# A change to a kernel

A Trainium2 kernel in raw Bass. Each change is traced through the code before it is run; then its result is given, and at the end why.

## The inputs

From the reference program:

~~~python
kernel_name = 'mk_adaln_ffn_d1_seqx_r4_f74301'
_drawn_inputs = setup_inputs
def setup_inputs(seed: int=0):
    np.random.seed(seed)
    _w = jnp.asarray
    def _rec_inputs():
        import jax
        import jax.numpy as jnp
        _rk = jax.random.key(seed)
        x = -1.394e-06 + 0.9999 * jax.random.normal(jax.random.fold_in(_rk, 1), (16, 256, 512), jnp.float32)
        _lenS = 256 - jax.random.randint(jax.random.fold_in(_rk, 7), (16,), 0, max(1, 256 // 4) + 1, jnp.int32)
        _lenS2 = 256 - jax.random.randint(jax.random.fold_in(_rk, 8), (16,), 0, max(1, 256 // 4) + 1, jnp.int32)
        cond_2048 = -0.00499425 + 1.0058 * jax.random.normal(jax.random.fold_in(_rk, 11), (16, 512), jnp.float32)
        return (x, cond_2048)
    x, cond_2048 = _rec_inputs()
    def _L0_cond_setup():
        import jax, jax.numpy as jnp
        import numpy as np
        B, T, D = (16, 128, 512)
        key = jax.random.key(seed)
        k0, k1, k2, k3 = jax.random.split(key, 4)
        scale = 1.0 / np.sqrt(D)
        return {'initial_state': jax.random.normal(k0, (B, D), jnp.float32), 'inputs': jax.random.normal(k1, (B, T, D), jnp.float32), 'W_ih': jax.random.normal(k2, (D, 3 * D), jnp.float32) * scale, 'W_hh': jax.random.normal(k3, (D, 3 * D), jnp.float32) * scale, 'b_ih': jnp.zeros((3 * D,), jnp.float32), 'b_hh': jnp.zeros((3 * D,), jnp.float32)}
    _L0_cond_all = _L0_cond_setup()
    _L0_cond_in = {k: v for k, v in _L0_cond_all.items() if k in ('W_ih', 'W_hh', 'b_ih', 'b_hh')}
    del _L0_cond_all
    def _L0_ffn_setup():
        import jax, jax.numpy as jnp
        import numpy as np
        IN_F, OUT_F = (512, 512)
        N_EXPERTS, RANK, TOP_K = (8, 128, 2)
        key = jax.random.key(seed)
        k_x, k_r, k_a, k_b = jax.random.split(key, 4)
        hidden_states = jax.random.normal(k_x, (4, 1024, IN_F), dtype=jnp.float32)
        router_w = jax.random.normal(k_r, (IN_F, N_EXPERTS), dtype=jnp.float32) * IN_F ** (-0.5)
        Wa = jax.random.normal(k_a, (N_EXPERTS, IN_F, RANK), dtype=jnp.float32) * IN_F ** (-0.5)
        Wb = jax.random.normal(k_b, (N_EXPERTS, RANK, OUT_F), dtype=jnp.float32) * RANK ** (-0.5)
        return {'hidden_states': hidden_states, 'router_w': router_w, 'Wa': Wa, 'Wb': Wb}
    _L0_ffn_all = _L0_ffn_setup()
    _L0_ffn_in = {k: v for k, v in _L0_ffn_all.items() if k in ('router_w', 'Wa', 'Wb')}
    del _L0_ffn_all
    return {'x': x, 'cond_2048': cond_2048, 'L0_cond_W_ih': _L0_cond_in['W_ih'], 'L0_cond_W_hh': _L0_cond_in['W_hh'], 'L0_cond_b_ih': _L0_cond_in['b_ih'], 'L0_cond_b_hh': _L0_cond_in['b_hh'], 'L0_ffn_router_w': _L0_ffn_in['router_w'], 'L0_ffn_Wa': _L0_ffn_in['Wa'], 'L0_ffn_Wb': _L0_ffn_in['Wb']}
def setup_inputs(seed=0):
    import zlib
    import numpy as np
    out = dict(_drawn_inputs(seed))
    spreads = {'L0_cond_b_ih': (0.0, 0.1), 'L0_cond_b_hh': (0.0, 0.1)}
    factors = {}
    for name, (base, spread) in spreads.items():
        noise = np.random.default_rng([zlib.crc32(name.encode()), seed]).standard_normal(out[name].shape)
        drawn = base * np.exp(spread * noise) if base else spread * noise
        out[name] = jnp.asarray(drawn.astype(out[name].dtype))
    for name, factor in factors.items():
        out[name] = (out[name] * factor).astype(out[name].dtype)
    return out
~~~

## The kernel

This version passes the check below. Parts that the changes do not touch are left out, as marked.

~~~python
from contextlib import ExitStack
import concourse.bass as bass
from concourse import mybir
F32 = mybir.dt.float32
F16 = mybir.dt.float16
U32 = mybir.dt.uint32
ALU = mybir.AluOpType
ACT = mybir.ActivationFunctionType
P = 128
PART_SCALE = 128.0
PROD_SCALE = PART_SCALE * PART_SCALE
TERMS = ((0, 0), (0, 1), (1, 0))
NORM_FLOOR = 1e-12
HN, RG, ZG = 0, 1, 2
def wait(eng, sem, value):
    if value > 0:
        eng.wait_ge(sem, value)
def gru_moe_kernel(nc, x, cond, W_ih, W_hh, b_ih, b_hh, router_w, Wa, Wb, out):
    B, T, D = x.shape
    NE, _, R = Wa.shape
    K = D // P
    S = P // B
    NB = T // S
    assert B * 2 == 32 and R == P and D == K * P and K == 4 and NE == S == 8
    x_blocks = x.rearrange("b (n t) d -> n t b d", t=S)
    out_blocks = out.rearrange("b (n t) d -> n t b d", t=S)
    with ExitStack() as ctx:
        def sb(name, shape, dt=F32):
            return ctx.enter_context(nc.sbuf_tensor(name, shape, dt))
        def ps(name, shape):
            return ctx.enter_context(nc.psum_tensor(name, shape, F32))
        def sem(name):
            return ctx.enter_context(nc.semaphore(name))
        HH_STAGES = 2
        whh32 = sb("whh32", [P, HH_STAGES, 3, K, P])
        wih32 = sb("wih32", [P, K, 3, D])
        ih_place = wih32[:, :, :, :].rearrange("p k g n -> p (k g n)")
        hh_place = whh32[:, :, :, :, :].rearrange("p k g j c -> p (k g j c)")
        wb32 = ih_place[:, 0:NE * D].rearrange("p (e n) -> p e n", e=NE)
        wa32 = [place[:, n0:n0 + 2 * NE * R].rearrange("p (k e r) -> p k e r", k=2, e=NE)[:, k, :, :]
                for place, n0 in ((ih_place, NE * D), (hh_place, 0)) for k in range(2)]
# ... lines 42 to 45 left out
        wa = sb("wa", [P, 2, K, NE, R], F16)
        wb = sb("wb", [P, 2, NE, D], F16)
# ... lines 48 to 64 left out
        XIN, XS = 5, 3
        cond_sb = sb("cond_sb", [P, P])
# ... lines 67 to 72 left out
        HB = 3
# ... lines 74 to 102 left out
        acc = sb("acc", [P, D])
        outb = sb("outb", [P, D])
        gates = [ps(f"gates{i}", [P, 4 * P]) for i in range(2)]
        pairs = [ps(f"pairs{i}", [P, 4 * P]) for i in range(2)]
        nbank = ps("nbank", [P, 4 * P])
        ybank = ps("ybank", [P, 4 * P])
        obank = ps("obank", [P, 4 * P])
        rbank = ps("rbank", [P, 4 * P])
        consts_ready = sem("consts_ready")
        cond_loaded = sem("cond_loaded")
        bias_loaded = sem("bias_loaded")
        bias_step = sem("bias_step")
        whh_loaded = [sem(f"whh{k}_loaded") for k in range(K)]
        wih_loaded = [sem(f"wih{k}_loaded") for k in range(K)]
        wa_loaded, wb_loaded, rw_loaded = sem("wa_loaded"), sem("wb_loaded"), sem("rw_loaded")
        hi_split = sem("hi_split")
        weights_split = sem("weights_split")
# ... lines 120 to 127 left out
        seeded = sem("seeded")
        gi_done = sem("gi_done")
        gi_ready = sem("gi_ready")
# ... lines 131 to 133 left out
        z_turned = sem("z_turned")
# ... lines 135 to 143 left out
        both_parts_ready = sem("both_parts_ready")
# ... lines 145 to 157 left out
        ylo_ready = sem("ylo_ready")
        o_done = sem("o_done")
        acc_done = sem("acc_done")
        out_sent = sem("out_sent")
        N_CONST = 18
        SQ_STEPS, TOP_STEPS, RN_STEPS, COMB_STEPS = 2, 2, 2, 4
        DOWN, UP, ADD = S + 4, S + 5, S + 5
        AHEAD = 4
        SPLITS = []
        def split_ih(k):
            for g in range(2):
                src = wih32[:, k, g, :].rearrange("p (j c) -> p j c", j=K)
                parts = [wx[:, p, k, :, g * P:(g + 1) * P] for p in range(2)]
                SPLITS.append((wih_loaded[k], 16, src, parts[0], [(src, parts[0], parts[1])]))
            rows = wih32[:, k, 2, :].rearrange("p (j m c) -> p j m c", m=K, c=32)
            cols = [win[:, p, k, :, :].rearrange("p m (j c) -> p j m c", c=32) for p in range(2)]
            low = [(rows[:, :, m, :], cols[0][:, :, m, :], cols[1][:, :, m, :]) for m in range(K)]
            SPLITS.append((wih_loaded[k], 16, rows, cols[0], low))
        def split_hh(k):
            for g, col in ((0, RG), (1, ZG), (2, HN)):
                src = whh32[:, k % HH_STAGES, g, :, :]
                parts = [whh[:, p, k, :, col * P:(col + 1) * P] for p in range(2)]
                SPLITS.append((whh_loaded[k], 16, src, parts[0], [(src, parts[0], parts[1])]))
        for k in (0, 2, 1, 3):
            split_ih(k)
        N_IH_SPLITS = len(SPLITS)
        split_hh(0)
        split_hh(1)
        GI_AT = len(SPLITS)
        split_hh(2)
        split_hh(3)
        N_GRU_SPLITS = len(SPLITS)
        SPLITS.append((rw_loaded, 16 * K, rw32[:, :, :], rw[:, 0, :, :],
                       [(rw32[:, :, :], rw[:, 0, :, :], rw[:, 1, :, :])]))
        for e in range(0, NE, 2):
            SPLITS.append((wb_loaded, 16, wb32[:, e:e + 2, :], wb[:, 0, e:e + 2, :],
                           [(wb32[:, e:e + 2, :], wb[:, 0, e:e + 2, :], wb[:, 1, e:e + 2, :])]))
        for k in range(K):
            SPLITS.append((wa_loaded, 16 * K * K, wa32[k], wa[:, 0, k, :, :],
                           [(wa32[k], wa[:, 0, k, :, :], wa[:, 1, k, :, :])]))
        def splits_before(n):
            return sum(len(SPLITS[i][4]) for i in range(n))
        LATE_SPLITS = [[N_GRU_SPLITS + n for n in ns] for ns in ([], [0], [1], [2], [3], [4, 5], [6], [7, 8])]
        X_AT = 6
        def past(n):
            return n // S % HB
        block = ctx.enter_context(nc.Block())
        @block.sync
        def _(sp):
            def load_x(b):
                wait(sp, acc_done, (b - XIN) * NE + 1)
                sp.dma_start(xin[:, b % XIN, :], x_blocks[b]).then_inc(xin_loaded[b % 2], 16)
            def turn_x(b):
                sp.wait_ge(xlo_ready, b + 1)
                wait(sp, pair_done, S // 2 * (b - XS + 1))
                wait(sp, gi_done, K * (b - XS + 1))
                for part in range(2):
                    sp.dma_start_transpose(xs[:, b % XS, part, :, :], xh[:, b % 2, part, :]).then_inc(x_turned[b % 2], 16)
            def store(f):
                sp.wait_ge(acc_done, (f + 1) * NE)
                sp.dma_start(out_blocks[f], outb[:, :]).then_inc(out_sent, 16)
            def load_ih(k):
                sp.dma_start(wih32[:, k, :, :].rearrange("p g n -> p (g n)"), W_ih[k * P:(k + 1) * P, :]
                             ).then_inc(wih_loaded[k], 16)
            def load_hh(k):
                if k >= HH_STAGES:
                    sp.wait_ge(weights_split, splits_before(N_IH_SPLITS + 3 * (k - HH_STAGES + 1)))
                sp.dma_start(whh32[:, k % HH_STAGES, :, :, :].rearrange("p g j c -> p (g j c)"),
                             W_hh.rearrange("(j k c) n -> k j c n", j=K, k=K)[k]).then_inc(whh_loaded[k], 16)
            load_x(0)
            load_x(1)
            load_ih(0)
            load_ih(1)
            sp.wait_ge(consts_ready, 2)
            for j in range(K):
                for tile, vector in ((bias_h, b_hh), (bias_i, b_ih)):
                    sp.dma_start(tile[32 * j:32 * j + 2, :, :],
                                 vector.rearrange("(o g j c) -> j o g c", o=1, g=3, j=K)[j].broadcast_to([2, 3, P])
                                 ).then_inc(bias_loaded, 16)
                n0 = 2 * D + j * P
                sp.dma_start(bias_n[32 * j:32 * j + K, :], b_ih[n0:n0 + P].rearrange("(m c) -> m c", c=32)
                             ).then_inc(bias_loaded, 16)
                sp.dma_start(cond_sb[32 * j:32 * j + B, :], cond[:, j * P:(j + 1) * P]).then_inc(cond_loaded, 16)
            turn_x(0)
            turn_x(1)
            load_x(2)
            load_hh(1)
            load_x(3)
            for k in range(K):
                sp.dma_start(rw32[:, k, :], router_w.rearrange("(j k c) e -> k j c e", j=K, k=K)[k]
                             ).then_inc(rw_loaded, 16)
            load_hh(2)
            load_hh(3)
            turn_x(2)
            sp.wait_ge(weights_split, splits_before(N_GRU_SPLITS))
            sp.dma_start(wb32, Wb.rearrange("e r n -> r e n")).then_inc(wb_loaded, 16)
            for k in range(K):
                for j in range(K):
                    d0 = j * P + k * 32
                    sp.dma_start(wa32[k][32 * j:32 * j + 32, :, :],
                                 Wa[:, d0:d0 + 32, :].rearrange("e p r -> p e r")).then_inc(wa_loaded, 16)
            for i in range(NB + 2):
                if i >= 2:
# ... lines 261 to 263 left out
                if i + 3 < NB:
                    turn_x(i + 3)
            sp.wait_ge(out_sent, 16 * NB)
        @block.gpsimd
        def _(pool):
            nc.gpsimd.memset(cond_sb[:, :], 0.0).then_inc(consts_ready, 1)
            nc.gpsimd.memset(bias_h[:, :, :], 0.0)
            nc.gpsimd.memset(bias_i[:, :, :], 0.0)
# ... lines 272 to 280 left out
            nc.gpsimd.memset(step_rows[:, 1:2], 1.0).then_inc(consts_ready, 1)
            pool.wait_ge(consts_ready, 10)
            for j in range(K):
                own = slice(32 * j, 32 * j + B)
                nc.gpsimd.memset(low_row[32 * j:32 * j + 1, :], 0.0)
                nc.gpsimd.memset(step_rows[own, 0:1], 1.0).then_inc(consts_ready, 1)
                nc.gpsimd.memset(step_rows[own, 1:2], 0.0).then_inc(consts_ready, 1)
            def split_x(b):
                pool.wait_ge(xhi_ready, b + 1)
                pool.wait_ge(x_scaled, b - 2)
                pool.wait_ge(both_parts_ready, 2 * ((b - 3) * S + X_AT + 3))
                nc.gpsimd.tensor_tensor(xh[:, b % 2, 1, :], x128[:, :], xh[:, b % 2, 0, :], ALU.subtract
                                        ).then_inc(xlo_ready, 1)
            def add_squares(f):
                pool.wait_ge(sq_ready, f + 1)
                nc.gpsimd.tensor_tensor(sq2[:, :], sq[:, 0:2 * P], sq[:, 2 * P:4 * P], ALU.add).then_inc(sq_step, 1)
                pool.wait_ge(sq_step, f * SQ_STEPS + 1)
                wait(pool, ssum_done, f)
                nc.gpsimd.tensor_tensor(sqs[:, :], sq2[:, 0:P], sq2[:, P:2 * P], ALU.add).then_inc(sq_step, 1)
            def invert_norm(f):
                r0, most = f * RN_STEPS, NORM_FLOOR * PROD_SCALE
                pool.wait_ge(ssum_read, f + 1)
                nc.gpsimd.tensor_scalar(normf[:, :], ssum[:, :], PROD_SCALE, most * most, ALU.mult, ALU.max
                                        ).then_inc(rnorm_step, 1)
                pool.wait_ge(rnorm_step, r0 + 1)
                wait(pool, wt_ready, f)
                nc.gpsimd.tensor_tensor(rnorm[:, :], normf[:, :], root_pow[:, :], ALU.pow).then_inc(rnorm_step, 1)
            def gaps(f):
                pool.wait_ge(top_step, f * TOP_STEPS + 1)
                wait(pool, wt_ready, f)
                nc.gpsimd.tensor_tensor(gap[:, 0:1], top[:, 0:1], top[:, 1:2], ALU.subtract).then_inc(gap_ready, 1)
                nc.gpsimd.tensor_tensor(gap[:, 1:2], top[:, 1:2], top[:, 0:1], ALU.subtract).then_inc(gap_ready, 1)
                pool.wait_ge(top_step, (f + 1) * TOP_STEPS)
                nc.gpsimd.tensor_copy(top_no[:, :], top_at[:, :]).then_inc(gap_ready, 1)
            def combine(f):
# ... lines 316 to 320 left out
                for t in range(2):
                    nc.gpsimd.tensor_scalar(pick[:, t, :], expert_no[:, :], top_no[:, t:t + 1], wts[:, t:t + 1],
                                            ALU.is_equal, ALU.mult).then_inc(comb_step, 1)
                pool.wait_ge(comb_step, c0 + 3)
                wait(pool, acc_done, f * NE)
                nc.gpsimd.tensor_tensor(comb[:, :], pick[:, 0, :], pick[:, 1, :], ALU.add).then_inc(comb_step, 1)
            if NB > 3:
# ... lines 328 to 334 left out
                    split_x(f + 4)
        @block.scalar
        def _(act):
            for k in (2, 3):
                act.dma_start(wih32[:, k, :, :].rearrange("p g n -> p (g n)"), W_ih[k * P:(k + 1) * P, :]
                              ).then_inc(wih_loaded[k], 16)
            act.dma_start(whh32[:, 0, :, :, :].rearrange("p g j c -> p (g j c)"),
                          W_hh.rearrange("(j k c) n -> k j c n", j=K, k=K)[0]).then_inc(whh_loaded[0], 16)
            def split_weights(n):
                loaded, count, src, hi, _ = SPLITS[n]
                act.wait_ge(loaded, count)
                nc.scalar.activation(hi, src, ACT.Copy, scale=PART_SCALE).then_inc(hi_split, 1)
            def split_x(b):
                act.wait_ge(xin_loaded[b % 2], 16 * (b // 2 + 1))
                wait(act, x_turned[b % 2], 32 * (b // 2))
                nc.scalar.activation(xh[:, b % 2, 0, :], xin[:, b % XIN, :], ACT.Copy, scale=PART_SCALE
                                     ).then_inc(xhi_ready, 1)
            def scale_x(b):
                wait(act, xlo_ready, b)
                nc.scalar.activation(x128[:, :], xin[:, b % XIN, :], ACT.Copy, scale=PART_SCALE).then_inc(x_scaled, 1)
            def seed(n):
                q = n % 2
                act.wait_ge(pair_done, n // 2 + 1)
                wait(act, z_turned, n - 1)
                nc.scalar.activation(gates[n % 2][:, 0:3 * P], pairs[n // 2 % 2][:, 0:3 * P], ACT.Copy,
                                     scale=step_rows[:, q:q + 1]).then_inc(seeded, 1)
            def add_gi_bias(b, m):
                act.wait_ge(gi_done, K * b + m + 1)
                nc.scalar.activation(gi_n[:, b % 2, m, :], nbank[:, 0:P], ACT.Identity,
                                     bias=bias_n_scaled[:, m:m + 1]).then_inc(gi_ready, 1)
            def copy_high(n):
                act.wait_ge(hhi_ready, n + 2)
                nc.scalar.activation(hparts[:, past(n), :, n % S, 0:B], st[:, :, 0:B], ACT.Copy
                                     ).then_inc(both_parts_ready, 1)
            def gru_step(n):
                act.wait_ge(rh_summed, n + 1)
                nc.scalar.activation(rr[:, :], pre[:, RG, :, :].rearrange("p k b -> p (k b)"), ACT.Sigmoid,
                                     scale=1 / PROD_SCALE).then_inc(r_ready, 1)
                act.wait_ge(z_summed, n + 1)
                zpre = pre[:, ZG, :, :].rearrange("p k b -> p (k b)")
                nc.scalar.activation(zz[:, :, :].rearrange("p k b -> p (k b)"), zpre, ACT.Sigmoid,
                                     scale=1 / PROD_SCALE).then_inc(z_ready, 1)
                nc.scalar.activation(omz[:, :], zpre, ACT.Sigmoid, scale=-1 / PROD_SCALE)
                act.wait_ge(npre_ready, n + 1)
                nc.scalar.activation(nn[:, :], npre[:, :, :].rearrange("p k b -> p (k b)"), ACT.Tanh,
                                     scale=1 / PROD_SCALE).then_inc(n_ready, 1)
            def square(f):
                wait(act, sq_step, (f - 1) * SQ_STEPS + 1)
                act.wait_ge(h_ready, (f + 1) * S + 1)
                nc.scalar.activation(sq[:, :], hist[:, f % HB, :, :, :].rearrange("p k s b -> p (k s b)"), ACT.Square
                                     ).then_inc(sq_ready, 1)
            def gather_states(f, part):
                act.wait_ge(both_parts_ready, 2 * ((f + 1) * S + 1))
                wait(act, logits_done, f)
                nc.scalar.activation(hf[:, part, :, :].rearrange("p k (s b) -> p (k s) b", b=B),
                                     hparts[:, f % HB, :, :, part * B:(part + 1) * B].rearrange(
                                         "p k s b -> p (k s) b"), ACT.Copy).then_inc(hf_ready, 1)
            def read_norm(f):
                act.wait_ge(ssum_done, f + 1)
                nc.scalar.activation(ssum[:, :], rbank[:, NE:NE + 1], ACT.Copy).then_inc(ssum_read, 1)
            def weigh(f):
                act.wait_ge(rnorm_step, (f + 1) * RN_STEPS)
                act.wait_ge(gap_ready, 3 * f + 2)
                wait(act, comb_step, f * COMB_STEPS)
                nc.scalar.activation(wt[:, :], gap[:, :], ACT.Sigmoid, scale=rnorm[:, :]).then_inc(wt_ready, 1)
            def split_y(m):
                act.wait_ge(y_done, m + 1)
                wait(act, o_done, m - 1)
                nc.scalar.activation(y[:, m % 2, 0, :], ybank[:, 0:P], ACT.Copy, scale=1 / PART_SCALE
                                     ).then_inc(yhi_ready, 1)
            def beside(n):
                i, s = n // S, n % S
                if 0 <= n - DOWN < T:
                    split_y(n - DOWN)
                if n + 2 < T:
                    seed(n + 2)
                if s == 0 and 1 <= i <= NB:
                    square(i - 1)
                if s in (1, 2) and 1 <= i <= NB:
                    gather_states(i - 1, s - 1)
                if s == 4 and 1 <= i <= NB:
                    weigh(i - 1)
                if s % 2 and i + 1 < NB:
                    add_gi_bias(i + 1, s // 2)
                if s == 1 and 1 <= i <= NB:
                    read_norm(i - 1)
                if s == X_AT and i + 3 < NB:
                    split_x(i + 3)
                if s == X_AT + 1 and i + 3 < NB:
                    scale_x(i + 3)
                if i == 0:
                    for w in LATE_SPLITS[s]:
                        split_weights(w)
            act.wait_ge(consts_ready, 4)
            nc.scalar.activation(table_use[:, :], ones[:, :], ACT.Sigmoid)
            split_x(0)
            split_x(1)
            for n in range(N_GRU_SPLITS):
                if n == GI_AT:
                    act.wait_ge(bias_step, 2)
                    for m in range(K):
                        add_gi_bias(0, m)
                split_weights(n)
            split_x(2)
            copy_high(-1)
            act.wait_ge(consts_ready, N_CONST)
            act.wait_ge(primed, 2)
            seed(0)
            seed(1)
            for n in range(T):
                gru_step(n)
                copy_high(n)
                beside(n)
            for n in range(T, T + ADD):
                beside(n)
        @block.vector
        def _(dve):
            def split_x(b):
                dve.wait_ge(xhi_ready, b + 1)
                nc.vector.scalar_tensor_tensor(out=xh[:, b % 2, 1, :], in0=xin[:, b % XIN, :], scalar=PART_SCALE,
                                               in1=xh[:, b % 2, 0, :], op0=ALU.mult, op1=ALU.subtract
                                               ).then_inc(xlo_ready, 1)
            def split_weights(n):
                dve.wait_ge(hi_split, n + 1)
                for src, hi, lo in SPLITS[n][4]:
                    nc.vector.scalar_tensor_tensor(out=lo, in0=src, scalar=PART_SCALE, in1=hi, op0=ALU.mult,
                                                   op1=ALU.subtract).then_inc(weights_split, 1)
            def prepare_bias():
                dve.wait_ge(bias_loaded, 16 * 3 * K)
                nc.vector.transpose(bias_n_turned[:, :], bias_n[:, :]).then_inc(bias_step, 1)
                dve.wait_ge(bias_step, 1)
                nc.vector.tensor_scalar(bias_n_scaled[:, :], bias_n_turned[:, 0:K], PROD_SCALE, None, ALU.mult
                                        ).then_inc(bias_step, 1)
                nc.vector.tensor_tensor(bias_s[:, RG:ZG + 1, :], bias_h[:, 0:2, :], bias_i[:, 0:2, :], ALU.add
                                        ).then_inc(bias_step, 1)
                nc.vector.tensor_copy(bias_s[:, HN, :], bias_h[:, 2, :]).then_inc(bias_step, 1)
                dve.wait_ge(bias_step, 4)
                nc.vector.tensor_scalar(bias_hi[:, :, :], bias_s[:, :, :], PART_SCALE, None, ALU.mult
                                        ).then_inc(bias_step, 1)
                dve.wait_ge(bias_step, 5)
                dve.wait_ge(consts_ready, N_CONST)
                nc.vector.tensor_scalar(bias_own[:, :, :], bias_hi[:, :, :], low_row[:, :], None, ALU.mult
                                        ).then_inc(bias_step, 1)
                dve.wait_ge(bias_step, 6)
                nc.vector.scalar_tensor_tensor(out=bias_row[:, :, :].rearrange("p g c -> p (g c)"),
                                               in0=bias_s[:, :, :].rearrange("p g c -> p (g c)"), scalar=PART_SCALE,
                                               in1=bias_own[:, :, :].rearrange("p g c -> p (g c)"),
                                               op0=ALU.mult, op1=ALU.subtract).then_inc(bias_step, 1)
            def high_low(n):
                dve.wait_ge(h_ready, n + 2)
                nc.vector.tensor_tensor(hparts[:, past(n), :, n % S, B:2 * B], hist[:, past(n), :, n % S, :],
                                        st[:, :, 0:B], ALU.subtract).then_inc(both_parts_ready, 1)
            def prepare_state():
                dve.wait_ge(cond_loaded, 16 * K)
                nc.vector.transpose(cond_t[:, :, :].rearrange("p k c -> p (k c)"), cond_sb[:, :]).then_inc(cond_turned, 1)
                dve.wait_ge(cond_turned, 1)
                nc.vector.tensor_scalar(hist[:, past(-1), :, S - 1, :], cond_t[:, :, 0:B], PART_SCALE, None, ALU.mult
                                        ).then_inc(h_ready, 1)
                dve.wait_ge(h_ready, 1)
                dve.wait_ge(primed, 2)
                nc.vector.tensor_copy(st[:, :, 0:B], hist[:, past(-1), :, S - 1, :]).then_inc(hhi_ready, 1)
                dve.wait_ge(hhi_ready, 1)
                high_low(-1)
            def gru_step(n):
                g = gates[n % 2]
                dve.wait_ge(gates_done, n + 1)
                nc.vector.transpose(tr[:, 0:2 * K, :].rearrange("p k c -> p (k c)"), g[:, 0:2 * P]
                                    ).then_inc(rh_turned, 1)
                dve.wait_ge(rh_turned, n + 1)
                nc.vector.tensor_tensor(pre[:, 0:2, :, :].rearrange("p g k b -> p (g k) b"), tr[:, 0:2 * K, 0:B],
                                        tr[:, 0:2 * K, B:2 * B], ALU.add).then_inc(rh_summed, 1)
                nc.vector.transpose(tr[:, 2 * K:3 * K, :].rearrange("p k c -> p (k c)"), g[:, 2 * P:3 * P]
                                    ).then_inc(z_turned, 1)
                dve.wait_ge(z_turned, n + 1)
                nc.vector.tensor_tensor(pre[:, ZG, :, :], tr[:, 2 * K:3 * K, 0:B], tr[:, 2 * K:3 * K, B:2 * B],
                                        ALU.add).then_inc(z_summed, 1)
                dve.wait_ge(r_ready, n + 1)
                nc.vector.tensor_tensor(rhn[:, :, :].rearrange("p k b -> p (k b)"), rr[:, :],
                                        pre[:, HN, :, :].rearrange("p k b -> p (k b)"), ALU.mult).then_inc(rhn_ready, 1)
                if n % S == 0:
                    dve.wait_ge(gi_ready, K * (n // S + 1))
                dve.wait_ge(rhn_ready, n + 1)
                nc.vector.tensor_tensor(npre[:, :, :], rhn[:, :, :], gi_n[:, n // S % 2, :, n % S * B:(n % S + 1) * B],
                                        ALU.add).then_inc(npre_ready, 1)
                dve.wait_ge(z_ready, n + 1)
                nc.vector.tensor_tensor(v[:, :, :], zz[:, :, :], hist[:, past(n - 1), :, (n - 1) % S, :], ALU.mult)
                dve.wait_ge(n_ready, n + 1)
                nc.vector.scalar_tensor_tensor(out=u[:, :], in0=nn[:, :], scalar=PART_SCALE, in1=omz[:, :],
                                               op0=ALU.mult, op1=ALU.mult).then_inc(u_ready, 1)
                dve.wait_ge(u_ready, n + 1)
                uu = u[:, :].rearrange("p (k b) -> p k b", b=B)
                nc.vector.tensor_tensor(st[:, :, 0:B], uu, v[:, :, :], ALU.add).then_inc(hhi_ready, 1)
                nc.vector.tensor_tensor(hist[:, past(n), :, n % S, :], uu, v[:, :, :], ALU.add).then_inc(h_ready, 1)
                high_low(n)
            def rank_experts(f):
                dve.wait_ge(logits_done, f + 1)
                wait(dve, gap_ready, 3 * f)
                nc.vector.max(top[:, :], rbank[:, 0:NE]).then_inc(top_step, 1)
                dve.wait_ge(top_step, f * TOP_STEPS + 1)
                nc.vector.max_index(top_at[:, :], top[:, :], rbank[:, 0:NE]).then_inc(top_step, 1)
            def split_y(m):
                dve.wait_ge(yhi_ready, m + 1)
                nc.vector.scalar_tensor_tensor(out=y[:, m % 2, 1, :], in0=ybank[:, 0:P], scalar=1 / PART_SCALE,
                                               in1=y[:, m % 2, 0, :], op0=ALU.mult, op1=ALU.subtract
                                               ).then_inc(ylo_ready, 1)
            def add_expert(m):
                f, e = m // NE, m % NE
                dve.wait_ge(o_done, m + 1)
                if e == 0:
                    dve.wait_ge(comb_step, (f + 1) * COMB_STEPS)
                if e == NE - 1:
                    wait(dve, out_sent, 16 * f)
                wait(dve, acc_done, m)
                nc.vector.scalar_tensor_tensor(out=(outb if e == NE - 1 else acc)[:, :], in0=obank[:, :],
                                               scalar=comb[:, e:e + 1],
                                               in1=(xin[:, f % XIN, :] if e == 0 else acc[:, :]),
                                               op0=ALU.mult, op1=ALU.add).then_inc(acc_done, 1)
            def beside(n):
                i, s = n // S, n % S
                if 0 <= n - ADD < T:
                    add_expert(n - ADD)
                if 0 <= n - DOWN < T:
                    split_y(n - DOWN)
                if s == 3 and 1 <= i <= NB:
                    rank_experts(i - 1)
                if i == 0:
                    for w in LATE_SPLITS[s]:
                        split_weights(w)
            split_x(0)
            split_x(1)
            prepare_bias()
            for n in range(N_GRU_SPLITS):
                if n == N_IH_SPLITS:
                    prepare_state()
                split_weights(n)
            split_x(2)
            for n in range(T):
                gru_step(n)
                beside(n)
            for n in range(T, T + ADD):
                beside(n)
        @block.tensor
        def _(pe):
            def turned(b, k, part):
                return xs[:, b % XS, part, k, :]
            def pair_part(p, half):
                bank, b, t0 = pairs[p % 2], 2 * p // S, 2 * p % S * B
                if half == 0:
                    wait(pe, seeded, 2 * (p - 1))
                    for j in range(K):
                        rows = slice(32 * j, 32 * j + 2)
                        nc.tensor.matmul(bank[32 * j:32 * j + 32, 0:3 * P], scale_rows[rows, :],
                                         bias_row[rows, :, :].rearrange("p g c -> p (g c)"), start=True, stop=False,
                                         skip_group_check=True, tile_position=(32 * j, 32 * j))
                    pe.wait_ge(x_turned[b % 2], 32 * (b // 2 + 1))
                for k in (2 * half, 2 * half + 1):
                    for ph, pw in TERMS:
                        for j in range(K):
                            mm = nc.tensor.matmul(bank[32 * j:32 * j + 32, P:3 * P], turned(b, k, ph)[:, t0:t0 + 2 * B],
                                                  wx[:, pw, k, j, :], start=False, stop=(k == K - 1),
                                                  skip_group_check=True)
                if half:
                    mm.then_inc(pair_done, 1)
# ... lines 598 to 607 left out
            def state_part(n):
# ... lines 609 to 617 left out
                for k in range(K):
                    for j in range(K):
                        mm = nc.tensor.matmul(g[32 * j:32 * j + 32, 0:3 * P], prior[:, k, :], whh[:, 0, k, j, :],
                                              start=False, stop=(k == K - 1), skip_group_check=True)
                mm.then_inc(gates_done, 1)
            def logits(f):
                pe.wait_ge(hf_ready, 2 * (f + 1))
                wait(pe, top_step, f * TOP_STEPS)
                pe.wait_ge(ssum_read, f + 1)
                n = 0
                for k in range(K):
                    for ph, pw in TERMS:
                        mm = nc.tensor.matmul(rbank[:, 0:NE], hf[:, ph, k, :], rw[:, pw, k, :], start=(n == 0),
                                              stop=(n == 3 * K - 1), skip_group_check=True)
                        n += 1
                mm.then_inc(logits_done, 1)
            def sum_squares(f):
                pe.wait_ge(sq_step, (f + 1) * SQ_STEPS)
                wait(pe, top_step, f * TOP_STEPS)
                nc.tensor.matmul(rbank[:, NE:NE + 1], sqs[:, :], ones[:, :], start=True, stop=True,
                                 skip_group_check=True).then_inc(ssum_done, 1)
            def expert_down(m):
                f, e = m // NE, m % NE
                wait(pe, ylo_ready, m)
                if e == 0:
                    pe.wait_ge(both_parts_ready, 2 * ((f + 1) * S + 1))
                n = 0
                for k in range(K):
                    for ph, pw in TERMS:
                        mm = nc.tensor.matmul(ybank[:, 0:P], wa[:, pw, k, e, :],
                                              hparts[:, f % HB, k, :, ph * B:(ph + 1) * B],
                                              start=(n == 0), stop=(n == 3 * K - 1))
                        n += 1
                mm.then_inc(y_done, 1)
            def expert_up(m):
                pe.wait_ge(ylo_ready, m + 1)
                wait(pe, acc_done, m)
                for n, (ph, pw) in enumerate(TERMS):
                    mm = nc.tensor.matmul(obank[:, :], y[:, m % 2, ph, :], wb[:, pw, m % NE, :],
                                          start=(n == 0), stop=(n == 2))
                mm.then_inc(o_done, 1)
            def beside(n):
                i, s = n // S, n % S
                if 0 <= n - DOWN < T:
                    expert_down(n - DOWN)
                if i + 1 < NB:
                    n_part(i + 1, s // 2, s % 2)
                if 0 <= n - UP < T:
                    expert_up(n - UP)
                if n + AHEAD < T:
                    pair_part((n + AHEAD) // 2, n % 2)
                if s == 1 and 1 <= i <= NB:
                    sum_squares(i - 1)
                if s == 3 and 1 <= i <= NB:
                    logits(i - 1)
            pe.wait_ge(consts_ready, N_CONST)
            zeros = st[:, :, :].rearrange("p k c -> p (k c)")
            for g in gates:
                for c in range(3):
                    mm = nc.tensor.matmul(g[:, c * P:(c + 1) * P], zeros, zeros, start=(c == 0), stop=(c == 2),
                                          skip_group_check=True)
                mm.then_inc(primed, 1)
            pe.wait_ge(bias_step, 7)
            pe.wait_ge(weights_split, splits_before(N_IH_SPLITS))
            for m in range(K):
                n_part(0, m, 0)
                n_part(0, m, 1)
            for p in range(AHEAD // 2):
                pair_part(p, 0)
                pair_part(p, 1)
            pe.wait_ge(weights_split, splits_before(N_GRU_SPLITS))
            for n in range(T):
                if n == S:
                    pe.wait_ge(weights_split, splits_before(len(SPLITS)))
                state_part(n)
                beside(n)
            for n in range(T, T + ADD):
                beside(n)
_INS = ['x', 'cond_2048', 'L0_cond_W_ih', 'L0_cond_W_hh', 'L0_cond_b_ih', 'L0_cond_b_hh', 'L0_ffn_router_w',
        'L0_ffn_Wa', 'L0_ffn_Wb']
def kernel(**inputs):
    import numpy as np
    import concourse.bacc as bacc
    from concourse.bass_utils import run_bass_kernel_spmd
    nc = bacc.Bacc("TRN2", target_bir_lowering=False, num_devices=1)
    arrays, args = {}, []
    for name in _INS:
        a = np.ascontiguousarray(inputs[name])
        arrays[f"in_{name}"] = a
        args.append(nc.dram_tensor(f"in_{name}", a.shape, mybir.dt.from_np(a.dtype), kind="ExternalInput").ap())
    shape = inputs['x'].shape
    args.append(nc.dram_tensor("out_0", shape, F32, kind="ExternalOutput").ap())
    gru_moe_kernel(nc, *args)
    return run_bass_kernel_spmd(nc, [arrays], core_ids=[0]).results[0]["out_0"]
~~~

## The check

Each version is built for the chip and then run in the instruction-level simulator with its race detector on. The run must end, and the outputs must be finite and agree with the reference within bounds. A version can fail by a data race, a semaphore race, a deadlock, NaN or inf, wrong values, a read of memory that it has not written, or a refusal by the build. The simulator fills memory that was never written with NaN and refuses most reads of bytes that still belong to an earlier tile.

## Change 1, to the kernel above

~~~diff
--- before.py
+++ after.py
@@ -21,6 +21,8 @@
     K = D // P
     S = P // B
     NB = T // S
+    DOWN, UP, ADD = S + 4, S + 5, S + 5
+    AHEAD = 4
     assert B * 2 == 32 and R == P and D == K * P and K == 4 and NE == S == 8
     x_blocks = x.rearrange("b (n t) d -> n t b d", t=S)
     out_blocks = out.rearrange("b (n t) d -> n t b d", t=S)
@@ -31,8 +33,7 @@
             return ctx.enter_context(nc.psum_tensor(name, shape, F32))
         def sem(name):
             return ctx.enter_context(nc.semaphore(name))
-        HH_STAGES = 2
-        whh32 = sb("whh32", [P, HH_STAGES, 3, K, P])
+        whh32 = sb("whh32", [P, K, 3, K, P])
         wih32 = sb("wih32", [P, K, 3, D])
         ih_place = wih32[:, :, :, :].rearrange("p k g n -> p (k g n)")
         hh_place = whh32[:, :, :, :, :].rearrange("p k g j c -> p (k g j c)")
@@ -108,6 +109,12 @@
         ybank = ps("ybank", [P, 4 * P])
         obank = ps("obank", [P, 4 * P])
         rbank = ps("rbank", [P, 4 * P])
+        LAST = T - DOWN
+        last_y, last_o = [ybank, nbank], [obank] + pairs + gates
+        def y_at(m):
+            return ybank if m < LAST else last_y[(m - LAST) % 2]
+        def o_at(m):
+            return obank if m < LAST else last_o[(m - LAST) % len(last_o)]
         consts_ready = sem("consts_ready")
         cond_loaded = sem("cond_loaded")
         bias_loaded = sem("bias_loaded")
@@ -161,8 +168,6 @@
         out_sent = sem("out_sent")
         N_CONST = 18
         SQ_STEPS, TOP_STEPS, RN_STEPS, COMB_STEPS = 2, 2, 2, 4
-        DOWN, UP, ADD = S + 4, S + 5, S + 5
-        AHEAD = 4
         SPLITS = []
         def split_ih(k):
             for g in range(2):
@@ -175,29 +180,28 @@
             SPLITS.append((wih_loaded[k], 16, rows, cols[0], low))
         def split_hh(k):
             for g, col in ((0, RG), (1, ZG), (2, HN)):
-                src = whh32[:, k % HH_STAGES, g, :, :]
+                src = whh32[:, k, g, :, :]
                 parts = [whh[:, p, k, :, col * P:(col + 1) * P] for p in range(2)]
                 SPLITS.append((whh_loaded[k], 16, src, parts[0], [(src, parts[0], parts[1])]))
         for k in (0, 2, 1, 3):
             split_ih(k)
         N_IH_SPLITS = len(SPLITS)
-        split_hh(0)
-        split_hh(1)
-        GI_AT = len(SPLITS)
-        split_hh(2)
-        split_hh(3)
+        for k in (0, 1, 2, 3):
+            split_hh(k)
         N_GRU_SPLITS = len(SPLITS)
         SPLITS.append((rw_loaded, 16 * K, rw32[:, :, :], rw[:, 0, :, :],
                        [(rw32[:, :, :], rw[:, 0, :, :], rw[:, 1, :, :])]))
-        for e in range(0, NE, 2):
-            SPLITS.append((wb_loaded, 16, wb32[:, e:e + 2, :], wb[:, 0, e:e + 2, :],
-                           [(wb32[:, e:e + 2, :], wb[:, 0, e:e + 2, :], wb[:, 1, e:e + 2, :])]))
-        for k in range(K):
-            SPLITS.append((wa_loaded, 16 * K * K, wa32[k], wa[:, 0, k, :, :],
-                           [(wa32[k], wa[:, 0, k, :, :], wa[:, 1, k, :, :])]))
+        for half in range(2):
+            for e in range(half * NE // 2, (half + 1) * NE // 2):
+                SPLITS.append((wb_loaded, 16, wb32[:, e, :], wb[:, 0, e, :], [(wb32[:, e, :], wb[:, 0, e, :], wb[:, 1, e, :])]))
+            for k in range(K):
+                src = wa32[k][:, half * NE // 2:(half + 1) * NE // 2, :]
+                parts = [wa[:, p, k, half * NE // 2:(half + 1) * NE // 2, :] for p in range(2)]
+                SPLITS.append((wa_loaded, 16 * K * K, src, parts[0], [(src, parts[0], parts[1])]))
         def splits_before(n):
             return sum(len(SPLITS[i][4]) for i in range(n))
-        LATE_SPLITS = [[N_GRU_SPLITS + n for n in ns] for ns in ([], [0], [1], [2], [3], [4, 5], [6], [7, 8])]
+        LATE_SPLITS = [[N_GRU_SPLITS + n for n in ns] for ns in (
+            [], [], [], [0, 1], [2, 3], [4], [5, 6], [7, 8], [9, 10], [11, 12], [13, 14], [15, 16])]
         X_AT = 6
         def past(n):
             return n // S % HB
@@ -220,16 +224,14 @@
                 sp.dma_start(wih32[:, k, :, :].rearrange("p g n -> p (g n)"), W_ih[k * P:(k + 1) * P, :]
                              ).then_inc(wih_loaded[k], 16)
             def load_hh(k):
-                if k >= HH_STAGES:
-                    sp.wait_ge(weights_split, splits_before(N_IH_SPLITS + 3 * (k - HH_STAGES + 1)))
-                sp.dma_start(whh32[:, k % HH_STAGES, :, :, :].rearrange("p g j c -> p (g j c)"),
+                sp.dma_start(whh32[:, k, :, :, :].rearrange("p g j c -> p (g j c)"),
                              W_hh.rearrange("(j k c) n -> k j c n", j=K, k=K)[k]).then_inc(whh_loaded[k], 16)
             load_x(0)
-            load_x(1)
             load_ih(0)
             load_ih(1)
             sp.wait_ge(consts_ready, 2)
             for j in range(K):
+                sp.dma_start(cond_sb[32 * j:32 * j + B, :], cond[:, j * P:(j + 1) * P]).then_inc(cond_loaded, 16)
                 for tile, vector in ((bias_h, b_hh), (bias_i, b_ih)):
                     sp.dma_start(tile[32 * j:32 * j + 2, :, :],
                                  vector.rearrange("(o g j c) -> j o g c", o=1, g=3, j=K)[j].broadcast_to([2, 3, P])
@@ -237,20 +239,20 @@
                 n0 = 2 * D + j * P
                 sp.dma_start(bias_n[32 * j:32 * j + K, :], b_ih[n0:n0 + P].rearrange("(m c) -> m c", c=32)
                              ).then_inc(bias_loaded, 16)
-                sp.dma_start(cond_sb[32 * j:32 * j + B, :], cond[:, j * P:(j + 1) * P]).then_inc(cond_loaded, 16)
             turn_x(0)
-            turn_x(1)
-            load_x(2)
-            load_hh(1)
-            load_x(3)
+            load_x(1)
+            load_hh(2)
+            load_hh(3)
             for k in range(K):
                 sp.dma_start(rw32[:, k, :], router_w.rearrange("(j k c) e -> k j c e", j=K, k=K)[k]
                              ).then_inc(rw_loaded, 16)
-            load_hh(2)
-            load_hh(3)
+            load_x(2)
+            turn_x(1)
+            load_x(3)
+            sp.wait_ge(weights_split, splits_before(N_IH_SPLITS))
+            sp.dma_start(wb32, Wb.rearrange("e r n -> r e n")).then_inc(wb_loaded, 16)
             turn_x(2)
             sp.wait_ge(weights_split, splits_before(N_GRU_SPLITS))
-            sp.dma_start(wb32, Wb.rearrange("e r n -> r e n")).then_inc(wb_loaded, 16)
             for k in range(K):
                 for j in range(K):
                     d0 = j * P + k * 32
@@ -293,6 +295,8 @@
                                         ).then_inc(xlo_ready, 1)
             def add_squares(f):
                 pool.wait_ge(sq_ready, f + 1)
+                if f + 1 < NB:
+                    pool.wait_ge(both_parts_ready, 2 * ((f + 1) * S + 3))
                 nc.gpsimd.tensor_tensor(sq2[:, :], sq[:, 0:2 * P], sq[:, 2 * P:4 * P], ALU.add).then_inc(sq_step, 1)
                 pool.wait_ge(sq_step, f * SQ_STEPS + 1)
                 wait(pool, ssum_done, f)
@@ -338,8 +342,9 @@
             for k in (2, 3):
                 act.dma_start(wih32[:, k, :, :].rearrange("p g n -> p (g n)"), W_ih[k * P:(k + 1) * P, :]
                               ).then_inc(wih_loaded[k], 16)
-            act.dma_start(whh32[:, 0, :, :, :].rearrange("p g j c -> p (g j c)"),
-                          W_hh.rearrange("(j k c) n -> k j c n", j=K, k=K)[0]).then_inc(whh_loaded[0], 16)
+            for k in (0, 1):
+                act.dma_start(whh32[:, k, :, :, :].rearrange("p g j c -> p (g j c)"),
+                              W_hh.rearrange("(j k c) n -> k j c n", j=K, k=K)[k]).then_inc(whh_loaded[k], 16)
             def split_weights(n):
                 loaded, count, src, hi, _ = SPLITS[n]
                 act.wait_ge(loaded, count)
@@ -400,7 +405,7 @@
             def split_y(m):
                 act.wait_ge(y_done, m + 1)
                 wait(act, o_done, m - 1)
-                nc.scalar.activation(y[:, m % 2, 0, :], ybank[:, 0:P], ACT.Copy, scale=1 / PART_SCALE
+                nc.scalar.activation(y[:, m % 2, 0, :], y_at(m)[:, 0:P], ACT.Copy, scale=1 / PART_SCALE
                                      ).then_inc(yhi_ready, 1)
             def beside(n):
                 i, s = n // S, n % S
@@ -416,37 +421,46 @@
                     weigh(i - 1)
                 if s % 2 and i + 1 < NB:
                     add_gi_bias(i + 1, s // 2)
-                if s == 1 and 1 <= i <= NB:
+                if s == 2 and 1 <= i <= NB:
                     read_norm(i - 1)
                 if s == X_AT and i + 3 < NB:
                     split_x(i + 3)
-                if s == X_AT + 1 and i + 3 < NB:
                     scale_x(i + 3)
-                if i == 0:
-                    for w in LATE_SPLITS[s]:
+                if n < len(LATE_SPLITS):
+                    for w in LATE_SPLITS[n]:
                         split_weights(w)
+            def last_experts():
+                square(NB - 1)
+                for m in range(LAST, T):
+                    split_y(m)
+                    if m in (LAST, LAST + 1):
+                        gather_states(NB - 1, m - LAST)
+                    if m == LAST + 2:
+                        read_norm(NB - 1)
+                    if m == LAST + 4:
+                        weigh(NB - 1)
             act.wait_ge(consts_ready, 4)
             nc.scalar.activation(table_use[:, :], ones[:, :], ACT.Sigmoid)
             split_x(0)
-            split_x(1)
             for n in range(N_GRU_SPLITS):
-                if n == GI_AT:
+                if n == N_IH_SPLITS:
+                    split_x(1)
+                if n == N_IH_SPLITS + 3:
                     act.wait_ge(bias_step, 2)
                     for m in range(K):
                         add_gi_bias(0, m)
                 split_weights(n)
-            split_x(2)
             copy_high(-1)
             act.wait_ge(consts_ready, N_CONST)
             act.wait_ge(primed, 2)
             seed(0)
             seed(1)
+            split_x(2)
             for n in range(T):
                 gru_step(n)
                 copy_high(n)
                 beside(n)
-            for n in range(T, T + ADD):
-                beside(n)
+            last_experts()
         @block.vector
         def _(dve):
             def split_x(b):
@@ -534,7 +548,7 @@
                 nc.vector.max_index(top_at[:, :], top[:, :], rbank[:, 0:NE]).then_inc(top_step, 1)
             def split_y(m):
                 dve.wait_ge(yhi_ready, m + 1)
-                nc.vector.scalar_tensor_tensor(out=y[:, m % 2, 1, :], in0=ybank[:, 0:P], scalar=1 / PART_SCALE,
+                nc.vector.scalar_tensor_tensor(out=y[:, m % 2, 1, :], in0=y_at(m)[:, 0:P], scalar=1 / PART_SCALE,
                                                in1=y[:, m % 2, 0, :], op0=ALU.mult, op1=ALU.subtract
                                                ).then_inc(ylo_ready, 1)
             def add_expert(m):
@@ -545,7 +559,7 @@
                 if e == NE - 1:
                     wait(dve, out_sent, 16 * f)
                 wait(dve, acc_done, m)
-                nc.vector.scalar_tensor_tensor(out=(outb if e == NE - 1 else acc)[:, :], in0=obank[:, :],
+                nc.vector.scalar_tensor_tensor(out=(outb if e == NE - 1 else acc)[:, :], in0=o_at(m)[:, :],
                                                scalar=comb[:, e:e + 1],
                                                in1=(xin[:, f % XIN, :] if e == 0 else acc[:, :]),
                                                op0=ALU.mult, op1=ALU.add).then_inc(acc_done, 1)
@@ -557,22 +571,29 @@
                     split_y(n - DOWN)
                 if s == 3 and 1 <= i <= NB:
                     rank_experts(i - 1)
-                if i == 0:
-                    for w in LATE_SPLITS[s]:
+                if n < len(LATE_SPLITS):
+                    for w in LATE_SPLITS[n]:
                         split_weights(w)
+            def last_experts():
+                for m in range(LAST, T):
+                    split_y(m)
+                    add_expert(m - 1)
+                    if m == LAST + 3:
+                        rank_experts(NB - 1)
+                add_expert(T - 1)
             split_x(0)
-            split_x(1)
-            prepare_bias()
             for n in range(N_GRU_SPLITS):
                 if n == N_IH_SPLITS:
+                    prepare_bias()
+                    split_x(1)
                     prepare_state()
                 split_weights(n)
-            split_x(2)
             for n in range(T):
                 gru_step(n)
                 beside(n)
-            for n in range(T, T + ADD):
-                beside(n)
+                if n == 0:
+                    split_x(2)
+            last_experts()
         @block.tensor
         def _(pe):
             def turned(b, k, part):
@@ -638,22 +659,30 @@
                                  skip_group_check=True).then_inc(ssum_done, 1)
             def expert_down(m):
                 f, e = m // NE, m % NE
-                wait(pe, ylo_ready, m)
+                wait(pe, ylo_ready, m if m <= LAST else m - 1)
+                if m == LAST + 1:
+                    pe.wait_ge(gi_ready, K * NB)
                 if e == 0:
                     pe.wait_ge(both_parts_ready, 2 * ((f + 1) * S + 1))
                 n = 0
                 for k in range(K):
                     for ph, pw in TERMS:
-                        mm = nc.tensor.matmul(ybank[:, 0:P], wa[:, pw, k, e, :],
+                        mm = nc.tensor.matmul(y_at(m)[:, 0:P], wa[:, pw, k, e, :],
                                               hparts[:, f % HB, k, :, ph * B:(ph + 1) * B],
                                               start=(n == 0), stop=(n == 3 * K - 1))
                         n += 1
                 mm.then_inc(y_done, 1)
             def expert_up(m):
                 pe.wait_ge(ylo_ready, m + 1)
-                wait(pe, acc_done, m)
+                if m <= LAST:
+                    wait(pe, acc_done, m)
+                elif m < LAST + len(last_o):
+                    pe.wait_ge(seeded, T)
+                    pe.wait_ge(z_turned, T)
+                else:
+                    pe.wait_ge(acc_done, m - len(last_o) + 1)
                 for n, (ph, pw) in enumerate(TERMS):
-                    mm = nc.tensor.matmul(obank[:, :], y[:, m % 2, ph, :], wb[:, pw, m % NE, :],
+                    mm = nc.tensor.matmul(o_at(m)[:, :], y[:, m % 2, ph, :], wb[:, pw, m % NE, :],
                                           start=(n == 0), stop=(n == 2))
                 mm.then_inc(o_done, 1)
             def beside(n):
@@ -666,10 +695,20 @@
                     expert_up(n - UP)
                 if n + AHEAD < T:
                     pair_part((n + AHEAD) // 2, n % 2)
-                if s == 1 and 1 <= i <= NB:
+                if s == 2 and 1 <= i <= NB:
                     sum_squares(i - 1)
                 if s == 3 and 1 <= i <= NB:
                     logits(i - 1)
+            def last_experts():
+                expert_down(LAST)
+                expert_down(LAST + 1)
+                for m in range(LAST - 1, T):
+                    expert_up(m)
+                    if m + 3 < T:
+                        expert_down(m + 3)
+                    if m == LAST + 1:
+                        sum_squares(NB - 1)
+                        logits(NB - 1)
             pe.wait_ge(consts_ready, N_CONST)
             zeros = st[:, :, :].rearrange("p k c -> p (k c)")
             for g in gates:
@@ -687,12 +726,11 @@
                 pair_part(p, 1)
             pe.wait_ge(weights_split, splits_before(N_GRU_SPLITS))
             for n in range(T):
-                if n == S:
+                if n == DOWN:
                     pe.wait_ge(weights_split, splits_before(len(SPLITS)))
                 state_part(n)
                 beside(n)
-            for n in range(T, T + ADD):
-                beside(n)
+            last_experts()
 _INS = ['x', 'cond_2048', 'L0_cond_W_ih', 'L0_cond_W_hh', 'L0_cond_b_ih', 'L0_cond_b_hh', 'L0_ffn_router_w',
         'L0_ffn_Wa', 'L0_ffn_Wb']
 def kernel(**inputs):
~~~

### Trace

1. Hunks in order.
   - DOWN, UP, ADD and AHEAD move up (12, 13, 13, 4).
   - `whh32` goes from 2 to 4 slots.
   - LAST = 244, with `y_at` and `o_at` spreading late work over ybank/nbank and obank/pairs/gates.
   - `split_hh` uses slot k, and GI_AT is gone.
   - Late splits are cut into 17 entries, scheduled over n = 0..11.
   - SP loads are reordered: the `load_hh` wait is gone, and wb moves before `turn_x(2)`.
   - Pool `add_squares` gains a wait on both_parts_ready.
   - ACT issues hh 0 and 1. `read_norm` moves to s=2, `scale_x` to s=6, and `split_x(1)` and `split_x(2)` move.
   - ACT, DVE and PE get `last_experts` tails.
   - `sum_squares` moves to s=2, and the PE wait for all splits moves from n=8 to n=12.

2. Space. `whh32` grows by 2·3·128·4·... = 12288 B, to 24576 B per partition. The visible large buffers are whh32 and wih32 at 49152, wa and wb at 32768, wx, win and whh at about 49152, xin at 10240, and xs, xh and x128 at about 12288. hist and hparts add 12288, acc and outb 4096, gi_n 4096, and biases and small tiles perhaps 16000. That is near 190 KB against about 212992 B. Some declarations are left out, but the margin looks like tens of KB.

3. Staging aliases. `wb32` covers elements 0..4095 of wih32, which are slots 0, 1 and part of 2. Its DMA follows `wait_ge(weights_split, splits_before(N_IH_SPLITS))`. Each k gives 1+1+4 low writes, so the count is 24. The first 12 entries are all ih, and each DVE low split waits on `hi_split`, so ACT's reads are finished too. `wa32[0..1]` (4096..6143) lie in slots 2 and 3, and `wa32[2..3]` lie in whh32 slots 0 and 1. Their DMAs wait for 24+12 = 36. No reader is left behind. The dropped `load_hh` wait guarded slot reuse, and each k now has its own slot.

4. Split coverage. Offset 0 is rw, 1–4 wb, 5–8 wa, 9–12 wb and 13–16 wa. The schedule names 0..16 once each, ending at n=11, and the order matches `hi_split, n + 1`. `expert_down(0)` runs at n=12, after the moved PE wait. But does `logits(0)` at n=11 read rw before that wait? The rw splits run in `beside(3)`. `logits` waits for hf_ready 2 from ACT, whose gather waited for both_parts_ready 18. That count includes DVE's increment of step 7, issued after its rw low split, and ACT's hi split precedes its own gather. The Trainium skill (PSUM page) calls both queues strict FIFO, so rw is complete.

5. Startup cycle. SP runs load_x(0), the ih loads, biases and turn_x(0) (xlo_ready 1 from the first DVE op), then x1, hh2, hh3, rw, x2 and turn_x(1). ACT's `split_x(1)` sits at entry 12 and needs x1, which SP issues after turn_x(0) only. DVE runs `prepare_bias`, then `split_x(1)`, then `prepare_state`, which needs primed 2. PE primes before its waits. `add_gi_bias(0,m)` at entry 15 needs PE `n_part`, which needs bias_step 7, weights_split 24 and x turned. All of these come from work ahead of it. PE then waits for 36, and all hh loads precede any SP wait on `turn_x(2)`.

6. Does `turn_x(2)` lock up? It needs xlo_ready 3, which comes from DVE after step 0. Step 0 needs only the hh splits and the seeds. ACT's `split_x(2)` follows `seed(1)` and needs x2, already issued, and x_turned[0] 32. wa loads come after `turn_x(2)`, and the first wa split is at n=6. There is no cycle.

7. Shared counts. `load_x(2)` raises xin_loaded[0] from 16, and `split_x(0)` waits for 16. SP passed turn_x(0) first, so ACT had already used that wait. `load_x(3)` likewise follows `turn_x(1)`. DVE's third xlo_ready increment comes before Pool's first, since Pool's `split_x(3)` waits for both_parts_ready 18. The sources cannot mix.

8. `scale_x(b)` at s=6 waits for xlo_ready b. For b=3 that is DVE's `split_x(2)`. For a middle b=10 (n=62), Pool's `split_x(9)` needs step 55 and combine(5), whose acc_done 40 arrives at n=52. Both are earlier.

9. `add_squares(f)` waits for 2·(8(f+1)+3), the sum after step 8(f+1)+1. ACT's increment for the following step needs that step's DVE hhi_ready, and DVE's needs that step's r_ready, which ACT issues after its own increment for the step before, so no other mix reaches it early. PE's `sum_squares(f)` is at step 8(f+1)+2, after the step waited for. At f=31 the guard skips it, which matters because the total stops at 514. On PE the norm at s=2 still precedes logits at s=3. ACT `read_norm` at s=2 sits behind no later event, and `weigh` at s=4 gets rnorm in time.

10. Tail, y banks. The main loop ends with down 243, up 242 and add 242. `expert_down(244)` waits for ylo_ready 244, so ybank is free. 245 takes nbank with ylo_ready 244 and gi_ready 128, the final nbank read. 246 waits for 245, meaning 244 was read by ACT and then DVE. 247 waits for 246. Each bank is drained before its next writer. y slot reuse is held by ACT's `o_done, m - 1`.

11. Tail, o banks. 243 and 244 use obank with acc_done 243 and 244. 245 and 246 use pairs, and 247 and 248 use gates, after seeded 256 and z_turned 256. The last seed reads pairs and writes gates, and the z transpose is the last gates reader. 249 returns to obank with acc_done 245, exactly add(244). 250 needs 246, which frees pairs[0], and 255 needs 251. `o_at` agrees in PE and DVE. The new groups open with start=True and overwrite full banks, so old has_written bits do not matter.

12. Tail deadlock. PE reaches up(245) and down(248) (ylo_ready 247, with DVE split 246 needing only up(244)), then sum_squares and logits. logits needs ssum_read 32, from ACT after split_y(246), whose y_done 247 and o_done 245 are already issued. hf_ready 64 comes after split_y(245). Pool's add_squares(31) needs combine(30), with acc_done 240 and weigh(30) at n=252 both past. DVE's add(246) waits for up(246), which follows logits, and no logits input needs add(246). rank(31) comes at iteration 247. ACT's weigh(31) follows split_y(248) and waits on Pool gaps, fed by rank. DVE split_y(249) waits for weigh, then add(248) waits for comb_step 128, whose acc_done 248 came in iteration 248. This closes.

13. Output side. add(247) waits for out_sent 480 and add(255) for 496, both from stores whose acc_done counts are already reached. DVE makes add(243)..add(255) once each, so acc_done reaches 256.

14. Left out: `combine`, `n_part` and `state_part` in part, the Pool loop and some SP loop lines. The group check on `expert_up` in pairs, whose earlier groups used `skip_group_check=True`, is not shown either; the Trainium skill does not say how it acts.

15. Weighing. No printed access lacks an order, and every wait has its producer ahead of it. The riskiest new access is PE's write to pairs and gates from m=245, closed by `pe.wait_ge(seeded, T)` and `pe.wait_ge(z_turned, T)`. The forecast is a pass, with residual doubt over space and the group check.

Verdict before the run: it passes the check (chance of passing: 86 in 100).

### Result

The version passed the check. It also gave the right result on a Trainium2 chip.

## Why change 1 passed

A near version failed with a semaphore race:

~~~text
SemaphoreRace: Activation (I-1379) waits for semaphore $118 xin1_loaded >= 16, which can be met by SP (I-75) (incremented it to 16) and also by SP (I-83) (incremented it to 32): on hardware the wait may pass after either.
~~~

From that version to this one:

~~~diff
--- before.py
+++ after.py
@@ -248,6 +248,6 @@
                              ).then_inc(rw_loaded, 16)
             load_x(2)
+            turn_x(1)
             load_x(3)
-            turn_x(1)
             sp.wait_ge(weights_split, splits_before(N_IH_SPLITS))
             sp.dma_start(wb32, Wb.rearrange("e r n -> r e n")).then_inc(wb_loaded, 16)
~~~

The tightest spot is the reordered loads on SP. Blocks 1 and 3 share `xin_loaded[1]`, and ACT's `split_x(1)`, now placed after the twelve ih entries, waits for 16 on it.

The line that keeps this right is `turn_x(1)` ahead of `load_x(3)`. It waits for xlo_ready 2, which comes from DVE's `split_x(1)`. That in turn waits for xhi_ready 2, from ACT's activation after its own wait has passed. So the increment to 32 is issued only once the wait for 16 has been met. The version before change 1 had the same order.

The near version differs only in issuing `load_x(3)` first. Nothing then orders its DMA after ACT's wait for block 1 or after the increment of block 1's load, and the message names the result: an ACT wait for `xin1_loaded >= 16` that SP's increment to 16 or its increment to 32 can meet.

The deciding rule is the one behind the message: an increment that a `>=` wait does not count, and that could meet the wait in place of one it counts, must be ordered after the wait or after the increments that the wait counts. The DMA page gives the chip side: with two DMAs in flight on one semaphore, increments from the later one can fill the count before the earlier has fully landed. The near version on a chip: not run.

In the tail, the new banks are held by `pe.wait_ge(seeded, T)`, `pe.wait_ge(z_turned, T)`, `pe.wait_ge(gi_ready, K * NB)` and the acc_done distance of five.

The trace in hindsight. The forecast was right. Step 7 decided it: "`load_x(3)` likewise follows `turn_x(1)`" is the order the near version breaks, though the xlo_ready chain is spelled out only for block 0.

Step 5, "which SP issues after turn_x(0) only": SP also passes `sp.wait_ge(consts_ready, 2)`, fed by Pool memsets. Step 6, "Step 0 needs only the hh splits and the seeds": DVE also waits for gi_ready 4 at n=0. Step 5, "PE primes before its waits": PE first passes `pe.wait_ge(consts_ready, N_CONST)`, and its waits for bias_step and weights_split come after the priming matmuls. None of these opens a cycle.

Step 2's total rests partly on left-out declarations; steps 8 and 12 lean on the partly printed `combine`, step 5 on `n_part`. The pass settles the space doubt and the group check on pairs and gates.

To carry over. When loads that share a semaphore by parity are reordered, check that something between the two issues proves that the earlier count's wait has already passed or that the earlier load's increment has arrived, especially if the waiting instruction was also moved later.
